# A change to a kernel

A Trainium2 kernel in raw Bass. Each change is traced through the code before it is run; then its result is given, and at the end why.

## The inputs

From the reference program:

~~~python
kernel_name = 'mk_recurrent_d1_jaxref_r8_7a787b'
_drawn_inputs = setup_inputs
def setup_inputs(seed: int=0):
    np.random.seed(seed)
    _w = jnp.asarray
    def _L0_attn_setup():
        import jax, jax.numpy as jnp
        import numpy as np
        NUM_HEADS = 1
        LN_EPS = 1e-05
        key = jax.random.key(seed)
        ks = jax.random.split(key, 4)
        B, L, D = (8, 512, 128)
        x = jax.random.normal(ks[0], (B, L, D), dtype=jnp.float32)
        qkv_w = jax.random.normal(ks[1], (3 * D, D), dtype=jnp.float32) * np.float32(np.sqrt(1.0 / D))
        qkv_b = jnp.zeros((3 * D,), dtype=jnp.float32)
        proj_w = jax.random.normal(ks[2], (D, D), dtype=jnp.float32) * np.float32(np.sqrt(1.0 / D))
        proj_b = jnp.zeros((D,), dtype=jnp.float32)
        return {'x': x, 'norm_w': jnp.ones((D,), dtype=jnp.float32), 'norm_b': jnp.zeros((D,), dtype=jnp.float32), 'qkv_w': qkv_w, 'qkv_b': qkv_b, 'proj_w': proj_w, 'proj_b': proj_b}
    _L0_attn_in = _L0_attn_setup()
    def _L0_ffn_setup():
        import jax, jax.numpy as jnp
        import numpy as np
        TOP_K = 8
        key = jax.random.key(seed)
        ks = jax.random.split(key, 5)
        B, S, H = (2, 256, 128)
        E, F = (16, 352)
        return {'hidden_states': jax.random.normal(ks[0], (B, S, H), dtype=jnp.float32), 'router_w': jax.random.normal(ks[1], (E, H), dtype=jnp.float32) * (1.0 / np.sqrt(H)), 'gate_w': jax.random.normal(ks[2], (E, F, H), dtype=jnp.float32) * (1.0 / np.sqrt(H)), 'up_w': jax.random.normal(ks[3], (E, F, H), dtype=jnp.float32) * (1.0 / np.sqrt(H)), 'down_w': jax.random.normal(ks[4], (E, H, F), dtype=jnp.float32) * (1.0 / np.sqrt(F))}
    _L0_ffn_in = _L0_ffn_setup()
    _d = {'L0_attn_x': _L0_attn_in['x'], 'L0_attn_norm_w': _L0_attn_in['norm_w'], 'L0_attn_norm_b': _L0_attn_in['norm_b'], 'L0_attn_qkv_w': _L0_attn_in['qkv_w'], 'L0_attn_qkv_b': _L0_attn_in['qkv_b'], 'L0_attn_proj_w': _L0_attn_in['proj_w'], 'L0_attn_proj_b': _L0_attn_in['proj_b'], 'L0_ffn_router_w': _L0_ffn_in['router_w'], 'L0_ffn_gate_w': _L0_ffn_in['gate_w'], 'L0_ffn_up_w': _L0_ffn_in['up_w'], 'L0_ffn_down_w': _L0_ffn_in['down_w']}
    _x0 = _d['L0_attn_x']
    _d['L0_attn_x'] = jax.random.normal(jax.random.fold_in(jax.random.key(seed), 1), (4, 512, 128), dtype=_x0.dtype)
    del _x0
    return _d
def setup_inputs(seed=0):
    import zlib
    import numpy as np
    out = dict(_drawn_inputs(seed))
    spreads = {'L0_attn_norm_w': (1.0, 0.2),
     'L0_attn_norm_b': (0.0, 0.393),
     'L0_attn_qkv_b': (0.0, 0.351),
     'L0_attn_proj_b': (0.0, 0.561)}
    factors = {}
    for name, (base, spread) in spreads.items():
        noise = np.random.default_rng([zlib.crc32(name.encode()), seed]).standard_normal(out[name].shape)
        drawn = base * np.exp(spread * noise) if base else spread * noise
        out[name] = jnp.asarray(drawn.astype(out[name].dtype))
    for name, factor in factors.items():
        out[name] = (out[name] * factor).astype(out[name].dtype)
    return out
~~~

## The kernel

This version passes the check below.

~~~python
from contextlib import ExitStack
import concourse.bass as bass
from concourse import mybir
F32 = mybir.dt.float32
F32R = mybir.dt.float32r
ALU = mybir.AluOpType
ACT = mybir.ActivationFunctionType
AX_X = mybir.AxisListType.X
P = 128
LN_EPS = 1e-5
TOP_K = 8
LAG = 4
G_RING = 2
U_RING = 4
S_RING = 3
H_RING = 4
ROUND_LAG = 2
CHUNK = 2
STAGES = 3
WARM_UP = 14
AHEAD = 4
NEG = -3.4028235e38
def block_pattern(n, per_expert):
    out, f = [], n * P
    while f < (n + 1) * P:
        e = f // per_expert
        end = min((e + 1) * per_expert, (n + 1) * P)
        out.append((e, f - n * P, end - n * P))
        f = end
    return out
def gated_block(nc, x, columns, rows, routerT, w_all, dense_dram, out):
    B, L, D = x.shape
    E = routerT.shape[1]
    NB = w_all.shape[1]
    FE = NB * P // E
    CH = L // P
    NCHUNK = NB // CHUNK
    SCALE = float(L) ** -0.5
    assert D == P and L == 512 and NB % CHUNK == 0 and E * CH <= P
    patterns, pattern_of = [], []
    for n in range(NB):
        cut = block_pattern(n, FE)
        if not patterns or patterns[-1] != cut:
            patterns.append(cut)
        pattern_of.append(len(patterns) - 1)
    last_block = [max(n for n in range(NB) if pattern_of[n] == q) for q in range(len(patterns))]
    SLOTS = 4
    assert len(patterns) % SLOTS == 0
    def loads(q):
        return 16 * sum(len(patterns[k]) for k in range(q % SLOTS, q + 1, SLOTS))
    def prev(n, depth):
        if n >= depth:
            return 0, n - depth
        return -1, max(m for m in range(NB) if m % depth == n % depth)
    with ExitStack() as ctx:
        def sb(name, shape, dt=F32):
            return ctx.enter_context(nc.sbuf_tensor(name, shape, dt))
        def sem(name):
            return ctx.enter_context(nc.semaphore(name))
        psum = ctx.enter_context(nc.psum_tensor("psum", [P, 8, 512], F32))
        gate_ps = [psum[:, r, :] for r in range(G_RING)]
        up_ps = [psum[:, G_RING + r, :] for r in range(U_RING)]
        ffn_ps = psum[:, 6, :]
        misc = psum[:, 7, :]
        bias_ps = up_ps[U_RING - 1]
        w_hi = sb("w_hi", [P, NB, 3, P], F32R)
        w_lo = sb("w_lo", [P, NB, 3, P], F32R)
        xT_hi = sb("xT_hi", [P, B * L], F32R)
        xT_lo = sb("xT_lo", [P, B * L], F32R)
        xn = sb("xn", [P, B * CH, D])
        route = sb("route", [P, SLOTS, L])
        s_buf = sb("s_buf", [P, S_RING, L])
        h_hi = sb("h_hi", [P, H_RING, L], F32R)
        h_lo = sb("h_lo", [P, H_RING, L], F32R)
        stage = sb("stage", [P, STAGES, CHUNK * 3 * P])
        tail = stage[:, :, :].rearrange("p s n -> p (s n)")
        assert STAGES * CHUNK * 3 * P >= 3 * L
        yT = tail[:, 0:L]
        o_sb = tail[:, L:2 * L].rearrange("p (j d) -> p j d", j=CH)
        x_again = tail[:, 2 * L:3 * L].rearrange("p (j d) -> p j d", j=CH)
        col_sb = sb("col_sb", [P, columns.shape[1]])
        wqkv_raw = col_sb[:, 0:3 * D]
        wqkT = col_sb[:, 0:2 * D]
        wv_n = col_sb[:, 3 * D:4 * D]
        proj_sb = col_sb[:, 4 * D:5 * D]
        nw_col, nb_col, bv_col = (col_sb[:, 5 * D + i:5 * D + i + 1] for i in range(3))
        row_sb = sb("row_sb", [P, rows.shape[1]])
        nw_bc, bk_bc, pb_bc = row_sb[:, 0:D], row_sb[:, 2 * D:3 * D], row_sb[:, 4 * D:5 * D]
        bq_row = row_sb[0:1, D:2 * D]
        nb_bc = sb("nb_bc", [P, P])
        bv_bc = sb("bv_bc", [P, P])
        ident = sb("ident", [P, P])
        bkL_row = sb("bkL_row", [1, D])
        r_row = sb("r_row", [1, D])
        rt_raw = sb("rt_raw", [P, E])
        rt_hi = sb("rt_hi", [P, E], F32R)
        rt_lo = sb("rt_lo", [P, E], F32R)
        stats = sb("stats", [P, CH, 6])
        mv = sb("mv", [P, B * CH, 2])
        ve = sb("ve", [P, B * CH])
        mhalf = sb("mhalf", [P, B * CH])
        rstd = sb("rstd", [P, B * CH])
        r2 = sb("r2", [P, B * CH])
        r2_cur = sb("r2_cur", [P, CH])
        sm = sb("sm", [P, 4])
        rsum = sb("rsum", [P, 2 * 3 * CH])
        scratch = sb("scratch", [P, 4 * 129 + 2 * 130 + P])
        z = scratch[:, 0:CH * 129].rearrange("p (j d) -> p j d", j=CH)
        x_cur = scratch[:, 0:L]
        mat_a = scratch[:, 516:516 + 129]
        mat_b = scratch[:, 646:646 + D]
        out_bias = scratch[:, 776:776 + D]
        NR = 3 * CH
        lg = scratch[:, 0:NR * E].rearrange("p (j e) -> p j e", e=E)
        lr = scratch[:, NR * E:2 * NR * E].rearrange("p (j e) -> p j e", e=E)
        ex = scratch[:, 2 * NR * E:3 * NR * E].rearrange("p (j e) -> p j e", e=E)
        dense = scratch[:, 3 * NR * E:4 * NR * E].rearrange("p (b e j) -> p b e j", e=E, j=CH)
        top8 = scratch[:, 4 * NR * E:4 * NR * E + NR * 8].rearrange("p (j k) -> p j k", k=8)
        denseT = scratch[0:E * CH, 0:3 * P]
        s_x = [sem(f"s_x{b}") for b in range(B)]
        s_const = sem("s_const")
        s_rtc = sem("s_rtc")
        s_wload = [sem(f"s_wload{i}") for i in range(STAGES)]
        s_whi, s_wlo_dve, s_wlo_pool = sem("s_whi"), sem("s_wlo_dve"), sem("s_wlo_pool")
        s_pattern = sem("s_pattern")
        s_route = [sem(f"s_route{i}") for i in range(SLOTS)]
        s_xagain, s_out = sem("s_xagain"), sem("s_out")
        s_ident = sem("s_ident")
        s_dve = sem("s_dve")
        s_pool = sem("s_pool")
        s_var, s_rstd, s_ln, s_r2 = sem("s_var"), sem("s_rstd"), sem("s_ln"), sem("s_r2")
        s_xpose, s_xhi, s_xlo = sem("s_xpose"), sem("s_xhi"), sem("s_xlo")
        s_rt = sem("s_rt")
        s_logit, s_lcopy, s_lmax, s_lexp = sem("s_logit"), sem("s_lcopy"), sem("s_lmax"), sem("s_lexp")
        s_dense, s_dT, s_dTcopy, s_dram = sem("s_dense"), sem("s_dT"), sem("s_dTcopy"), sem("s_dram")
        s_gate, s_up, s_down = sem("s_gate"), sem("s_up"), sem("s_down")
        s_silu, s_weighted, s_h, s_hhi, s_hlo = (sem("s_silu"), sem("s_weighted"), sem("s_h"), sem("s_hhi"),
                                                 sem("s_hlo"))
        s_nb, s_bias, s_attw = sem("s_nb"), sem("s_bias"), sem("s_attw")
        s_z, s_G, s_Gc, s_X, s_Xc, s_S = sem("s_z"), sem("s_G"), sem("s_Gc"), sem("s_X"), sem("s_Xc"), sem("s_S")
        s_smax, s_exp, s_w, s_M, s_Mc, s_P, s_Pc = (sem("s_smax"), sem("s_exp"), sem("s_w"), sem("s_M"),
                                                    sem("s_Mc"), sem("s_P"), sem("s_Pc"))
        s_obias = sem("s_obias")
        s_xcur, s_base, s_U, s_attn = sem("s_xcur"), sem("s_base"), sem("s_U"), sem("s_attn")
        s_y, s_yT, s_comb, s_res = sem("s_y"), sem("s_yT"), sem("s_comb"), sem("s_res")
        N_CONST = 2
        ATT0, ATT = 30, 10
        x_v = x.rearrange("b (p j) d -> b p j d", j=CH)
        out_v = out.rearrange("b (p j) d -> b p j d", j=CH)
        w_v = w_all.rearrange("p n k m -> p (n k m)")
        w_hi_v = w_hi[:, :, :, :].rearrange("p n k m -> p (n k m)")
        w_lo_v = w_lo[:, :, :, :].rearrange("p n k m -> p (n k m)")
        CW = CHUNK * 3 * P
        def by_pool(c):
            return c % 3 == 1
        def chunk_at(n):
            c = n // CHUNK + AHEAD - 1
            return c if n % CHUNK == 0 and AHEAD <= c < NCHUNK else -1
        def wait_split(eng, c):
            own = by_pool(c)
            eng.wait_ge(s_wlo_pool if own else s_wlo_dve, sum(by_pool(k) == own for k in range(c + 1)))
        def split_lo(eng, c):
            eng.wait_ge(s_whi, c + 1)
            eng.tensor_tensor(w_lo_v[:, c * CW:(c + 1) * CW], stage[:, c % STAGES, :],
                              w_hi_v[:, c * CW:(c + 1) * CW].bitcast(F32), ALU.subtract
                              ).then_inc(s_wlo_pool if by_pool(c) else s_wlo_dve, 1)
        def tile_cols(buf, t):
            return buf[:, bass.ds(t * L, L)]
        def store_dense(eng, first):
            eng.wait_ge(s_dTcopy, 1 if first else 2)
            lo, hi = (0, 1) if first else (1, B)
            dst = dense_dram.rearrange("(b e) (j p) -> (e j) b p", b=B, j=CH)[:, lo:hi, :]
            eng.dma_start(dst, denseT[:, 0:(hi - lo) * P].rearrange("q (b p) -> q b p", p=P)).then_inc(s_dram, 16)
        block = ctx.enter_context(nc.Block())
        @block.sync
        def _(sp):
            def load_weights(c):
                if c >= STAGES:
                    wait_split(sp, c - STAGES)
                sp.dma_start(stage[:, c % STAGES, :], w_v[:, c * CW:(c + 1) * CW]).then_inc(s_wload[c % STAGES], 16)
            def load_pattern(t, q, first):
                slot = q % SLOTS
                if q == (1 if first else 0):
                    sp.wait_ge(s_dram, 16 if first else 32)
                if q >= SLOTS:
                    sp.wait_ge(s_weighted, t * NB + last_block[q - SLOTS] + 1)
                elif not first:
                    sp.wait_ge(s_weighted, t * NB + (last_block[q - SLOTS + len(patterns)] + 1 - NB))
                for e, a, b in patterns[q]:
                    src = dense_dram[bass.ds(t * E + e, 1), :].broadcast_to([b - a, L])
                    sp.dma_start(route[a:b, slot, :], src).then_inc(s_route[slot], 16)
            sp.dma_start(xn[:, 0:CH, :], x_v[0]).then_inc(s_x[0], 16)
            load_weights(0)
            for b in range(1, B):
                if b < STAGES:
                    load_weights(b)
                sp.dma_start(xn[:, b * CH:(b + 1) * CH, :], x_v[b]).then_inc(s_x[b], 16)
            assert B >= STAGES
            for c in range(STAGES, AHEAD + 1):
                load_weights(c)
            store_dense(sp, True)
            load_weights(AHEAD + 1)
            for q in range(1, SLOTS):
                load_pattern(0, q, True)
            for n in range(NB):
                if n % CHUNK == 0 and n // CHUNK + AHEAD + 2 < NCHUNK:
                    load_weights(n // CHUNK + AHEAD + 2)
                for q in range(SLOTS, len(patterns)):
                    if last_block[q - SLOTS] == n:
                        load_pattern(0, q, True)
            with sp.Fori(1, B) as t:
                for q in range(len(patterns)):
                    load_pattern(t, q, False)
        @block.tensor
        def _(pe):
            def product(dst, lhi, llo, rhi, rlo, start, stop):
                nc.tensor.matmul(dst, lhi, rhi, start=start, stop=False)
                nc.tensor.matmul(dst, lhi, rlo, start=False, stop=False)
                return nc.tensor.matmul(dst, llo, rhi, start=False, stop=stop)
            def first_pattern():
                pe.wait_ge(s_dTcopy, 1)
                for j in range(CH):
                    last = nc.tensor.matmul(misc[:, j * P:(j + 1) * P],
                                            ident[0:E * CH, j:j + 1].broadcast_to([E * CH, P]), denseT[:, 0:P],
                                            start=True, stop=True)
                last.then_inc(s_pattern, 1)
            def gate_up(t, n, first):
                if first and n % CHUNK == 0:
                    wait_split(pe, n // CHUNK)
                xh, xl = tile_cols(xT_hi, t), tile_cols(xT_lo, t)
                dt, m = prev(n, G_RING)
                if not (first and dt < 0):
                    pe.wait_ge(s_silu, t * NB + (dt * NB + m + 1))
                product(gate_ps[n % G_RING], w_hi[:, n, 0, :], w_lo[:, n, 0, :], xh, xl, True, True).then_inc(s_gate, 1)
                if first and n == 1:
                    first_pattern()
                dt, m = prev(n, U_RING)
                if not (first and dt < 0):
                    pe.wait_ge(s_hlo, t * NB + (dt * NB + m + 1))
                product(up_ps[n % U_RING], w_hi[:, n, 1, :], w_lo[:, n, 1, :], xh, xl, True, True).then_inc(s_up, 1)
            def down(t, m, first):
                if m == 0 and not first:
                    pe.wait_ge(s_y, t)
                pe.wait_ge(s_hlo, t * NB + m + 1)
                product(ffn_ps, w_hi[:, m, 2, :], w_lo[:, m, 2, :], h_hi[:, m % H_RING, :], h_lo[:, m % H_RING, :],
                        m == 0, m == NB - 1).then_inc(s_down, 1)
            def transpose_x(b):
                pe.wait_ge(s_ln, b + 1)
                for j in range(CH):
                    last = nc.tensor.transpose(misc[:, j * P:(j + 1) * P], xn[:, b * CH + j, :], ident[:, :])
                last.then_inc(s_xpose, 1)
            def router(b):
                pe.wait_ge(s_xlo, b + 1)
                if b == 0:
                    pe.wait_ge(s_rt, 2)
                for j in range(CH):
                    c = slice((b * CH + j) * P, (b * CH + j + 1) * P)
                    last = product(misc[:, j * E:(j + 1) * E], xT_hi[:, c], xT_lo[:, c], rt_hi[:, :], rt_lo[:, :],
                                   True, True)
                last.then_inc(s_logit, 1)
            def dense_transpose(first):
                pe.wait_ge(s_dense, 1 if first else 2)
                for k in range(1 if first else B - 1):
                    last = nc.tensor.transpose(misc[0:E * CH, k * P:(k + 1) * P],
                                               dense[:, k, :, :].rearrange("p e j -> p (e j)"), ident[:, :])
                last.then_inc(s_dT, 1)
            def bias_products():
                pe.wait_ge(s_const, 16 * N_CONST)
                pe.wait_ge(s_nb, 1)
                nc.tensor.matmul(bias_ps[0:1, 0:2 * D], nb_col, wqkv_raw[:, 0:2 * D], start=True, stop=True)
                nc.tensor.matmul(bias_ps[:, 2 * D:3 * D], nb_bc[:, :], wqkv_raw[:, D:2 * D], start=True, stop=True)
                nc.tensor.matmul(bias_ps[:, 3 * D:4 * D], wqkv_raw[:, 2 * D:3 * D], nb_bc[:, :], start=True,
                                 stop=True).then_inc(s_bias, 1)
            def att_gram(t):
                pe.wait_ge(s_z, 2 * t + 2)
                for j in range(CH):
                    last = nc.tensor.matmul(misc[:, 0:D + 1], z[:, j, 0:D], z[:, j, 0:D + 1], start=(j == 0),
                                            stop=(j == CH - 1))
                last.then_inc(s_G, 1)
            def att_keys(t):
                pe.wait_ge(s_Gc, t + 1)
                nc.tensor.matmul(misc[:, 0:D], mat_a[:, 0:D], wqkT[:, D:2 * D], start=True, stop=True)
                nc.tensor.matmul(misc[0:1, D:2 * D], mat_a[:, D:D + 1], wqkT[:, D:2 * D], start=True,
                                 stop=True).then_inc(s_X, 1)
            def att_scores(t):
                pe.wait_ge(s_Xc, 2 * t + 2)
                nc.tensor.matmul(misc[:, 0:D], wqkT[:, 0:D], mat_b, start=True, stop=False)
                nc.tensor.matmul(misc[:, 0:D], bq_row, r_row[0:1, :], start=False,
                                 stop=True).then_inc(s_S, 1)
            def att_mix(t):
                pe.wait_ge(s_w, t + 1)
                nc.tensor.matmul(misc[:, 0:D], mat_a[:, 0:D], proj_sb[:, :], start=True, stop=True).then_inc(s_M, 1)
            def att_fold(t):
                pe.wait_ge(s_Mc, t + 1)
                nc.tensor.matmul(misc[:, 0:D], wv_n[:, :], mat_b, start=True, stop=True)
                nc.tensor.matmul(misc[:, D:2 * D], bv_bc[:, :], mat_b, start=True, stop=True).then_inc(s_P, 1)
            def att_out(t):
                pe.wait_ge(s_Pc, t + 1)
                pe.wait_ge(s_obias, t + 1)
                pe.wait_ge(s_xcur, t + 1)
                for j in range(CH):
                    last = nc.tensor.matmul(misc[:, j * D:(j + 1) * D], x_cur[:, j * P:(j + 1) * P], mat_a[:, 0:D],
                                            start=True, stop=True)
                last.then_inc(s_U, 1)
            def attention(t, n, n0):
                if n == n0:
                    att_gram(t)
                if n == n0 + 2:
                    att_keys(t)
                if n == n0 + 4:
                    att_scores(t)
                if n == n0 + 9:
                    att_mix(t)
                if n == n0 + 11:
                    att_fold(t)
                if n == n0 + 13:
                    att_out(t)
            def final_transpose(t1):
                pe.wait_ge(s_y, t1)
                pe.wait_ge(s_attn, t1)
                for j in range(CH):
                    last = nc.tensor.transpose(misc[:, j * P:(j + 1) * P], yT[:, j * P:(j + 1) * P], ident[:, :])
                last.then_inc(s_yT, 1)
            pe.wait_ge(s_ident, 1)
            for _ in range(WARM_UP):
                nc.tensor.matmul(bias_ps[:, 0:P], ident[:, :], ident[:, :], start=True, stop=True)
            transpose_x(0)
            router(0)
            bias_products()
            for n in range(NB):
                if n == U_RING - 1:
                    pe.wait_ge(s_attw, 5)
                gate_up(0, n, True)
                if n >= LAG:
                    down(0, n - LAG, True)
                if n == 0:
                    pe.wait_ge(s_lcopy, 1)
                    dense_transpose(True)
                if n == 3:
                    pe.wait_ge(s_route[0], 16)
                if n in (8, 13):
                    pe.wait_ge(s_lcopy, n // 5 + 1)
                if n in (3, 8, 13):
                    transpose_x(n // 5 + 1)
                if n in (6, 11, 16):
                    router(n // 5)
                if n == 25:
                    pe.wait_ge(s_lcopy, B)
                    dense_transpose(False)
                if n == ATT0:
                    pe.wait_ge(s_dTcopy, 2)
                attention(0, n, ATT0)
            with pe.Fori(1, B) as t:
                for n in range(NB):
                    gate_up(t, n, False)
                    if n < LAG:
                        down(t - 1, NB + n - LAG, False)
                    else:
                        down(t, n - LAG, False)
                    if n == LAG + 1:
                        final_transpose(t)
                    if n == ATT:
                        pe.wait_ge(s_comb, t)
                    attention(t, n, ATT)
            for m in range(NB - LAG, NB):
                down(B - 1, m, False)
            final_transpose(B)
        @block.scalar
        def _(act):
            def split_hi(c):
                act.wait_ge(s_wload[c % STAGES], 16 * (c // STAGES + 1))
                nc.scalar.copy(w_hi_v[:, c * CW:(c + 1) * CW], stage[:, c % STAGES, :]).then_inc(s_whi, 1)
            def silu(t, n, first):
                dt, m = prev(n, S_RING)
                if not (first and dt < 0):
                    act.wait_ge(s_h, t * NB + (dt * NB + m + 1))
                act.wait_ge(s_gate, t * NB + n + 1)
                nc.scalar.activation(s_buf[:, n % S_RING, :], gate_ps[n % G_RING], ACT.Silu).then_inc(s_silu, 1)
            def round_h(t, m, first):
                dt, k = prev(m, H_RING)
                if not (first and dt < 0):
                    act.wait_ge(s_down, t * NB + (dt * NB + k + 1))
                act.wait_ge(s_h, t * NB + m + 1)
                nc.scalar.copy(h_hi[:, m % H_RING, :], up_ps[m % U_RING]).then_inc(s_hhi, 1)
            def round_x(b):
                act.wait_ge(s_xpose, b + 1)
                nc.scalar.copy(xT_hi[:, b * L:(b + 1) * L], misc).then_inc(s_xhi, 1)
            def router_exp(first):
                act.wait_ge(s_lmax, 1 if first else 2)
                k = CH if first else NR
                nc.scalar.activation(ex[:, 0:k, :], ex[:, 0:k, :], ACT.Exp).then_inc(s_lexp, 1)
            def copy_logits(b):
                k = max(b - 1, 0) * CH
                if b == 1:
                    act.wait_ge(s_dram, 16)
                act.wait_ge(s_logit, b + 1)
                nc.scalar.copy(lg[:, k:k + CH, :], misc[:, 0:CH * E].rearrange("p (j e) -> p j e", e=E)
                               ).then_inc(s_lcopy, 1)
            def copy_denseT(first):
                k = 1 if first else B - 1
                act.wait_ge(s_dT, 1 if first else 2)
                nc.scalar.copy(denseT[:, 0:k * P], misc[0:E * CH, 0:k * P]).then_inc(s_dTcopy, 1)
            def copy_pattern():
                act.wait_ge(s_pattern, 1)
                nc.scalar.copy(route[:, 0, :], misc).then_inc(s_route[0], 16)
            def att_copy_gram(t):
                act.wait_ge(s_G, t + 1)
                nc.scalar.copy(mat_a, misc[:, 0:D + 1]).then_inc(s_Gc, 1)
            def att_copy_mix(t):
                act.wait_ge(s_M, t + 1)
                nc.scalar.copy(mat_b, misc[:, 0:D]).then_inc(s_Mc, 1)
            def att_copy_fold(t):
                act.wait_ge(s_obias, t + 1)
                nc.scalar.copy(mat_a[:, 0:D], misc[:, 0:D]).then_inc(s_Pc, 1)
            def att_exp(t):
                act.wait_ge(s_smax, t + 1)
                nc.scalar.activation(mat_a[:, 0:D], misc[:, 0:D], ACT.Exp, bias=sm[:, 1:2], scale=SCALE,
                                     accum_out=sm[:, 2:3]).then_inc(s_exp, 1)
            def ffn_silu(t1):
                act.wait_ge(s_down, t1 * NB)
                nc.scalar.activation(yT, ffn_ps, ACT.Silu).then_inc(s_y, 1)
            def load_again(t):
                act.dma_start(x_again, x_v[bass.ds(t, 1)].rearrange("b p j d -> (b p) j d")).then_inc(s_xagain, 16)
            def store(t):
                act.wait_ge(s_res, t + 1)
                act.dma_start(out_v[bass.ds(t, 1)].rearrange("b p j d -> (b p) j d"), o_sb).then_inc(s_out, 16)
            def attention(t, n, n0):
                if n == n0 + 1:
                    att_copy_gram(t)
                if n == n0 + 6:
                    att_exp(t)
                if n == n0 + 10:
                    att_copy_mix(t)
                if n == n0 + 12:
                    att_copy_fold(t)
            act.dma_start(rt_raw[:, :], routerT).then_inc(s_rtc, 16)
            act.dma_start(col_sb[:, :], columns).then_inc(s_const, 16)
            act.dma_start(row_sb[:, :], rows.broadcast_to([P, rows.shape[1]])).then_inc(s_const, 16)
            nc.scalar.preload_act_table(ACT.Exp)
            split_hi(0)
            round_x(0)
            split_hi(1)
            copy_logits(0)
            split_hi(2)
            router_exp(True)
            silu(0, 0, True)
            copy_denseT(True)
            silu(0, 1, True)
            copy_pattern()
            split_hi(3)
            for n in range(NB):
                if n > 1:
                    silu(0, n, True)
                if n >= ROUND_LAG:
                    round_h(0, n - ROUND_LAG, True)
                c = chunk_at(n)
                if c >= 0:
                    split_hi(c)
                if n in (4, 9, 14):
                    round_x(n // 5 + 1)
                if n in (7, 12, 17):
                    copy_logits(n // 5)
                if n == 20:
                    router_exp(False)
                if n == 26:
                    copy_denseT(False)
                    store_dense(act, False)
                attention(0, n, ATT0)
            wait_split(act, NCHUNK - 1)
            wait_split(act, NCHUNK - 2)
            wait_split(act, NCHUNK - 3)
            load_again(0)
            with act.Fori(1, B) as t:
                for n in range(NB):
                    if n == LAG:
                        ffn_silu(t)
                    silu(t, n, False)
                    if n < ROUND_LAG:
                        round_h(t - 1, NB + n - ROUND_LAG, False)
                    else:
                        round_h(t, n - ROUND_LAG, False)
                    attention(t, n, ATT)
                    if n == LAG + 4:
                        store(t - 1)
                    if n == LAG + 9:
                        act.wait_ge(s_out, 16 * t)
                        load_again(t)
            for m in range(NB - ROUND_LAG, NB):
                round_h(B - 1, m, False)
            ffn_silu(B)
            store(B - 1)
            act.wait_ge(s_out, 16 * B)
        @block.gpsimd
        def _(pool):
            count = [0]
            def step(ins):
                count[0] += 1
                ins.then_inc(s_pool, 1)
                pool.wait_ge(s_pool, count[0])
            def weigh(t, n, first):
                q = pattern_of[n]
                if n == 0 or pattern_of[n - 1] != q:
                    all_loads = loads(len(patterns) - SLOTS + q % SLOTS)
                    pool.wait_ge(s_route[q % SLOTS], t * all_loads + loads(q))
                pool.wait_ge(s_silu, t * NB + n + 1)
                s = s_buf[:, n % S_RING, :]
                nc.gpsimd.tensor_tensor(s, s, route[:, q % SLOTS, :], ALU.mult).then_inc(s_weighted, 1)
            def inverse_root(b):
                c = slice(b * CH, (b + 1) * CH)
                pool.wait_ge(s_var, b + 1)
                nc.gpsimd.tensor_tensor(rstd[:, c], ve[:, c], mhalf[:, c], ALU.pow).then_inc(s_rstd, 1)
            def second_root(b):
                c = slice(b * CH, (b + 1) * CH)
                pool.wait_ge(s_rstd, b + 1)
                step(nc.gpsimd.tensor_tensor(r2[:, c], mv[:, c, 1], rstd[:, c], ALU.mult))
                step(nc.gpsimd.tensor_tensor(r2[:, c], r2[:, c], rstd[:, c], ALU.mult))
                step(nc.gpsimd.tensor_scalar(r2[:, c], r2[:, c], LN_EPS, None, ALU.add))
                nc.gpsimd.tensor_tensor(r2[:, c], r2[:, c], mhalf[:, c], ALU.pow).then_inc(s_r2, 1)
            step(nc.gpsimd.memset(ident[:, :], 0.0))
            nc.gpsimd.affine_select(out=ident[:, :], in_=ident[:, :], compare_op=ALU.not_equal, fill=1.0, base=0,
                                    pattern=[[-1, P]], channel_multiplier=1).then_inc(s_ident, 1)
            step(nc.gpsimd.memset(mhalf[:, :], -0.5))
            inverse_root(0)
            inverse_root(1)
            split_lo(pool, 1)
            pool.wait_ge(s_const, 16 * N_CONST)
            nc.gpsimd.tensor_tensor(wv_n, wv_n, nw_bc, ALU.mult).then_inc(s_attw, 1)
            for n in range(NB):
                c = chunk_at(n)
                weigh(0, n, True)
                if c >= 0 and by_pool(c):
                    split_lo(pool, c)
                if n in (4, 6):
                    inverse_root(n // 2)
                if n in (5, 11, 17, 23):
                    second_root(n // 6)
            with pool.Fori(1, B) as t:
                for n in range(NB):
                    weigh(t, n, False)
        @block.vector
        def _(dve):
            count = [0]
            def step(ins):
                count[0] += 1
                ins.then_inc(s_dve, 1)
                dve.wait_ge(s_dve, count[0])
            def ln_stats(b):
                dve.wait_ge(s_x[b], 16)
                for j in range(CH):
                    last = nc.vector.bn_stats(stats[:, j, :], xn[:, b * CH + j, :])
                step(last)
                for j in range(CH):
                    last = nc.vector.bn_aggr(mv[:, b * CH + j, :], stats[:, j, :])
                step(last)
                c = slice(b * CH, (b + 1) * CH)
                nc.vector.tensor_scalar(ve[:, c], mv[:, c, 1], LN_EPS, None, ALU.add).then_inc(s_var, 1)
            def ln_apply(b):
                dve.wait_ge(s_rstd, b + 1)
                for j in range(b * CH, (b + 1) * CH):
                    last = nc.vector.tensor_scalar(xn[:, j, :], xn[:, j, :], mv[:, j, 0:1], rstd[:, j:j + 1],
                                                   ALU.subtract, ALU.mult)
                last.then_inc(s_ln, 1)
            def split_x(b):
                dve.wait_ge(s_xhi, b + 1)
                c = slice(b * L, (b + 1) * L)
                nc.vector.tensor_tensor(xT_lo[:, c], misc, xT_hi[:, c].bitcast(F32), ALU.subtract).then_inc(s_xlo, 1)
            def pick_top(k0, k):
                for j in range(k0, k0 + k):
                    last = nc.vector.max(top8[:, j, :], lg[:, j, :])
                step(last)
                for j in range(k0, k0 + k):
                    last = nc.vector.match_replace(lr[:, j, :], top8[:, j, :], lg[:, j, :], NEG)
                step(last)
            def shift_logits(k):
                nc.vector.tensor_tensor(ex[:, 0:k, :], lg[:, 0:k, :], top8[:, 0:k, 0:1].broadcast_to([P, k, E]),
                                        ALU.subtract).then_inc(s_lmax, 1)
            def mark_chosen(k):
                step(nc.vector.tensor_tensor(lr[:, 0:k, :], lr[:, 0:k, :], lg[:, 0:k, :], ALU.not_equal))
            def sum_chosen(first):
                k = CH if first else NR
                dve.wait_ge(s_lexp, 1 if first else 2)
                step(nc.vector.tensor_tensor(ex[:, 0:k, :], ex[:, 0:k, :], lr[:, 0:k, :], ALU.mult))
                step(nc.vector.tensor_reduce(rsum[:, 0:k], ex[:, 0:k, :], AX_X, ALU.add))
                step(nc.vector.reciprocal(rsum[:, NR:NR + k], rsum[:, 0:k]))
            def dense_weights(first):
                k = CH if first else NR
                for b in range(k // CH):
                    j = slice(b * CH, (b + 1) * CH)
                    last = nc.vector.tensor_tensor(
                        dense[:, b, :, :].rearrange("p e j -> p j e"), ex[:, j, :],
                        rsum[:, NR + b * CH:NR + (b + 1) * CH].unsqueeze(2).broadcast_to([P, CH, E]), ALU.mult)
                last.then_inc(s_dense, 1)
            def hidden(t, n):
                dve.wait_ge(s_up, t * NB + n + 1)
                dve.wait_ge(s_weighted, t * NB + n + 1)
                nc.vector.tensor_tensor(up_ps[n % U_RING], s_buf[:, n % S_RING, :], up_ps[n % U_RING],
                                        ALU.mult).then_inc(s_h, 1)
            def split_h(t, m):
                dve.wait_ge(s_hhi, t * NB + m + 1)
                nc.vector.tensor_tensor(h_lo[:, m % H_RING, :], up_ps[m % U_RING], h_hi[:, m % H_RING, :].bitcast(F32),
                                        ALU.subtract).then_inc(s_hlo, 1)
            def spread_norm_b():
                dve.wait_ge(s_const, 16 * N_CONST)
                step(nc.vector.memset(nb_bc[:, :], 1.0))
                nc.vector.tensor_scalar(nb_bc[:, :], nb_bc[:, :], nb_col, None, ALU.mult).then_inc(s_nb, 1)
            def fold_norm():
                dve.wait_ge(s_bias, 1)
                nc.vector.tensor_scalar(wqkT, wqkT, nw_col, None, ALU.mult).then_inc(s_attw, 1)
                step(nc.vector.tensor_tensor(bkL_row[:, :], bias_ps[0:1, D:2 * D], bk_bc[0:1, :], ALU.add))
                step(nc.vector.tensor_scalar(bkL_row[:, :], bkL_row[:, :], float(L), None, ALU.mult))
                nc.vector.tensor_tensor(bq_row, bias_ps[0:1, 0:D], bq_row, ALU.add).then_inc(s_attw, 1)
                nc.vector.tensor_tensor(bk_bc, bias_ps[:, 2 * D:3 * D], bk_bc, ALU.add).then_inc(s_attw, 1)
                nc.vector.tensor_scalar(bv_bc[:, :], bias_ps[:, 3 * D:4 * D], bv_col, None, ALU.add).then_inc(s_attw, 1)
            def att_copy_keys(t):
                dve.wait_ge(s_X, t + 1)
                nc.vector.scalar_tensor_tensor(out=mat_b, in0=bk_bc, scalar=mat_a[:, D:D + 1],
                                               in1=misc[:, 0:D], op0=ALU.mult, op1=ALU.add).then_inc(s_Xc, 1)
                nc.vector.tensor_tensor(r_row[:, :], misc[0:1, D:2 * D], bkL_row[:, :], ALU.add).then_inc(s_Xc, 1)
            def att_max(t, t2):
                dve.wait_ge(s_S, t + 1)
                nc.vector.tensor_reduce(sm[:, 0:1], misc[:, 0:D], AX_X, ALU.max).then_inc(s_dve, 1)
                dve.wait_ge(s_dve, t2 + 2)
                nc.vector.tensor_scalar(sm[:, 1:2], sm[:, 0:1], -SCALE, None, ALU.mult).then_inc(s_smax, 1)
            def att_normalise(t, t2):
                dve.wait_ge(s_exp, t + 1)
                nc.vector.reciprocal(sm[:, 3:4], sm[:, 2:3]).then_inc(s_dve, 1)
                dve.wait_ge(s_dve, t2 + 3)
                nc.vector.tensor_scalar(mat_a[:, 0:D], mat_a[:, 0:D], sm[:, 3:4], None, ALU.mult).then_inc(s_w, 1)
            def att_bias(t):
                dve.wait_ge(s_P, t + 1)
                nc.vector.tensor_tensor(out_bias, misc[:, D:2 * D], pb_bc, ALU.add).then_inc(s_obias, 1)
                v = xn[:, bass.ds(t * CH, CH), :]
                dve.wait_ge(s_obias, t + 1)
                nc.vector.tensor_tensor(v, v, out_bias.unsqueeze(1).broadcast_to([P, CH, D]),
                                        ALU.add).then_inc(s_base, 1)
            def att_finish(t):
                dve.wait_ge(s_U, t + 1)
                dve.wait_ge(s_base, t + 1)
                for j in range(CH):
                    v = xn[:, bass.ds(t * CH + j, 1), :].rearrange("p o d -> p (o d)")
                    last = nc.vector.scalar_tensor_tensor(out=v, in0=misc[:, j * D:(j + 1) * D],
                                                          scalar=r2_cur[:, j:j + 1], in1=v, op0=ALU.mult, op1=ALU.add)
                last.then_inc(s_attn, 1)
            def make_z(t, t2):
                nc.vector.tensor_copy(r2_cur[:, :], r2[:, bass.ds(t * CH, CH)]).then_inc(s_dve, 1)
                nc.vector.memset(z[:, :, D:D + 1], 1.0).then_inc(s_z, 1)
                dve.wait_ge(s_dve, t2 + 1)
                nc.vector.tensor_tensor(z[:, :, 0:D], xn[:, bass.ds(t * CH, CH), :],
                                        r2_cur[:, :].unsqueeze(2).broadcast_to([P, CH, D]), ALU.mult).then_inc(s_z, 1)
            def make_x_cur(t):
                nc.vector.tensor_tensor(x_cur, tile_cols(xT_hi, t).bitcast(F32), tile_cols(xT_lo, t).bitcast(F32),
                                        ALU.add).then_inc(s_xcur, 1)
            def attention(t, t3, n, n0):
                if n == n0 - 2:
                    make_z(t, t3)
                if n == n0 + 1:
                    dve.wait_ge(s_G, t + 1)
                    make_x_cur(t)
                if n == n0 + 2:
                    att_copy_keys(t)
                if n == n0 + 4:
                    att_max(t, t3)
                if n == n0 + 7:
                    att_normalise(t, t3)
                if n == n0 + 11:
                    att_bias(t)
                if n == n0 + 13:
                    att_finish(t)
            def combine(t):
                dve.wait_ge(s_yT, t + 1)
                dve.wait_ge(s_xagain, 16 * t + 16)
                nc.vector.tensor_tensor(o_sb, misc.rearrange("p (j d) -> p j d", j=CH),
                                        xn[:, bass.ds(t * CH, CH), :], ALU.mult).then_inc(s_comb, 1)
                dve.wait_ge(s_comb, t + 1)
                nc.vector.tensor_tensor(o_sb, o_sb, x_again, ALU.add).then_inc(s_res, 1)
            dve.wait_ge(s_rtc, 16)
            nc.vector.tensor_copy(rt_hi[:, :], rt_raw[:, :]).then_inc(s_rt, 1)
            dve.wait_ge(s_rt, 1)
            nc.vector.tensor_tensor(rt_lo[:, :], rt_raw[:, :], rt_hi[:, :].bitcast(F32),
                                    ALU.subtract).then_inc(s_rt, 1)
            ln_stats(0)
            ln_apply(0)
            split_lo(dve, 0)
            spread_norm_b()
            split_x(0)
            ln_stats(1)
            dve.wait_ge(s_lcopy, 1)
            pick_top(0, CH)
            shift_logits(CH)
            mark_chosen(CH)
            sum_chosen(True)
            dense_weights(True)
            fold_norm()
            ln_apply(1)
            split_lo(dve, 2)
            ln_stats(2)
            for n in range(NB):
                c = chunk_at(n)
                if n >= ROUND_LAG:
                    split_h(0, n - ROUND_LAG)
                hidden(0, n)
                if c >= 0 and not by_pool(c):
                    split_lo(dve, c)
                if n == 2:
                    split_lo(dve, 3)
                if n == 0:
                    ln_stats(3)
                if n in (5, 8):
                    ln_apply(n // 4 + 1)
                if n in (4, 9, 14):
                    split_x(n // 5 + 1)
                if n in (9, 14, 18):
                    dve.wait_ge(s_lcopy, n // 4)
                    pick_top((n // 4 - 2) * CH, CH)
                if n == 18:
                    shift_logits(NR)
                if n == 19:
                    mark_chosen(NR)
                if n == 22:
                    sum_chosen(False)
                if n == 23:
                    dense_weights(False)
                if n == ATT0 - 2:
                    dve.wait_ge(s_r2, B)
                    dve.wait_ge(s_dram, 32)
                attention(0, count[0], n, ATT0)
            base = count[0]
            with dve.Fori(1, B) as t:
                for n in range(NB):
                    if n < ROUND_LAG:
                        split_h(t - 1, NB + n - ROUND_LAG)
                    else:
                        split_h(t, n - ROUND_LAG)
                    hidden(t, n)
                    if n == LAG + 1:
                        combine(t - 1)
                    attention(t, t * 3 + base, n, ATT)
            for m in range(NB - ROUND_LAG, NB):
                split_h(B - 1, m)
            combine(B - 1)
def kernel(L0_attn_x, L0_attn_norm_w, L0_attn_norm_b, L0_attn_qkv_w, L0_attn_qkv_b, L0_attn_proj_w, L0_attn_proj_b,
           L0_ffn_router_w, L0_ffn_gate_w, L0_ffn_up_w, L0_ffn_down_w):
    import numpy as np
    import concourse.bacc as bacc
    from concourse.bass_utils import run_bass_kernel_spmd
    x = np.asarray(L0_attn_x)
    B, L, D = x.shape
    qkv_w = np.asarray(L0_attn_qkv_w)
    E, F, H = L0_ffn_gate_w.shape
    NB = E * F // P
    gate = np.asarray(L0_ffn_gate_w).reshape(NB, P, H).transpose(2, 0, 1)
    up = np.asarray(L0_ffn_up_w).reshape(NB, P, H).transpose(2, 0, 1)
    down = np.asarray(L0_ffn_down_w).transpose(0, 2, 1).reshape(NB, P, H).transpose(1, 0, 2)
    norm_w, norm_b, qkv_b, proj_b = (np.asarray(v) for v in (L0_attn_norm_w, L0_attn_norm_b, L0_attn_qkv_b,
                                                             L0_attn_proj_b))
    arrays = {
        "x": x,
        "columns": np.concatenate([qkv_w.T, qkv_w[2 * D:], np.asarray(L0_attn_proj_w).T, norm_w[:, None],
                                   norm_b[:, None], qkv_b[2 * D:, None]], axis=1),
        "rows": np.concatenate([norm_w, qkv_b, proj_b])[None, :],
        "routerT": np.asarray(L0_ffn_router_w).T, "w_all": np.stack([gate, up, down], axis=2),
    }
    arrays = {k: np.ascontiguousarray(v) for k, v in arrays.items()}
    nc = bacc.Bacc("TRN2", target_bir_lowering=False, num_devices=1)
    args = [nc.dram_tensor(k, v.shape, F32, kind="ExternalInput").ap() for k, v in arrays.items()]
    dense = nc.dram_tensor("dense_w", (B * E, L), F32, kind="Internal").ap()
    out = nc.dram_tensor("out", (B, L, D), F32, kind="ExternalOutput").ap()
    gated_block(nc, *args, dense, out)
    r = run_bass_kernel_spmd(nc, [arrays], core_ids=[0])
    return r.results[0]["out"]
~~~

## The check

Each version is built for the chip and then run in the instruction-level simulator with its race detector on. The run must end, and the outputs must be finite and agree with the reference within bounds. A version can fail by a data race, a semaphore race, a deadlock, NaN or inf, wrong values, a read of memory that it has not written, or a refusal by the build. The simulator fills memory that was never written with NaN and refuses most reads of bytes that still belong to an earlier tile.

## Change 1, to the kernel above

~~~diff
--- before.py
+++ after.py
@@ -164,6 +164,8 @@
             eng.tensor_tensor(w_lo_v[:, c * CW:(c + 1) * CW], stage[:, c % STAGES, :],
                               w_hi_v[:, c * CW:(c + 1) * CW].bitcast(F32), ALU.subtract
                               ).then_inc(s_wlo_pool if by_pool(c) else s_wlo_dve, 1)
+        def half(k):
+            return slice(k * L // 2, (k + 1) * L // 2)
         def tile_cols(buf, t):
             return buf[:, bass.ds(t * L, L)]
         def store_dense(eng, first):
@@ -362,9 +364,20 @@
                     if n == ATT:
                         pe.wait_ge(s_comb, t)
                     attention(t, n, ATT)
-            for m in range(NB - LAG, NB):
+            for m in range(NB - LAG, NB - 1):
                 down(B - 1, m, False)
-            final_transpose(B)
+            m = NB - 1
+            for k in range(2):
+                c = half(k)
+                pe.wait_ge(s_hlo, B * NB + k)
+                product(ffn_ps[:, c], w_hi[:, m, 2, :], w_lo[:, m, 2, :], h_hi[:, m % H_RING, c],
+                        h_lo[:, m % H_RING, c], False, True).then_inc(s_down, 1)
+            pe.wait_ge(s_attn, B)
+            for k in range(2):
+                pe.wait_ge(s_y, B + k)
+                for j in range(k * CH // 2, (k + 1) * CH // 2):
+                    last = nc.tensor.transpose(misc[:, j * P:(j + 1) * P], yT[:, j * P:(j + 1) * P], ident[:, :])
+                last.then_inc(s_yT, 1)
         @block.scalar
         def _(act):
             def split_hi(c):
@@ -427,7 +440,7 @@
             def attention(t, n, n0):
                 if n == n0 + 1:
                     att_copy_gram(t)
-                if n == n0 + 6:
+                if n == n0 + 7:
                     att_exp(t)
                 if n == n0 + 10:
                     att_copy_mix(t)
@@ -485,11 +498,21 @@
                     if n == LAG + 9:
                         act.wait_ge(s_out, 16 * t)
                         load_again(t)
-            for m in range(NB - ROUND_LAG, NB):
+            for m in range(NB - ROUND_LAG, NB - 1):
                 round_h(B - 1, m, False)
-            ffn_silu(B)
-            store(B - 1)
-            act.wait_ge(s_out, 16 * B)
+            m = NB - 1
+            act.wait_ge(s_down, (B - 1) * NB + prev(m, H_RING)[1] + 1)
+            act.wait_ge(s_h, B * NB)
+            for k in range(2):
+                nc.scalar.copy(h_hi[:, m % H_RING, half(k)], up_ps[m % U_RING][:, half(k)]).then_inc(s_hhi, 1)
+            for k in range(2):
+                act.wait_ge(s_down, B * NB + k)
+                nc.scalar.activation(yT[:, half(k)], ffn_ps[:, half(k)], ACT.Silu).then_inc(s_y, 1)
+            for k in range(2):
+                act.wait_ge(s_res, B + k)
+                j = slice(k * CH // 2, (k + 1) * CH // 2)
+                act.dma_start(out_v[B - 1][:, j, :], o_sb[:, j, :]).then_inc(s_out, 16)
+            act.wait_ge(s_out, 16 * (B + 1))
         @block.gpsimd
         def _(pool):
             count = [0]
@@ -660,7 +683,7 @@
                     att_copy_keys(t)
                 if n == n0 + 4:
                     att_max(t, t3)
-                if n == n0 + 7:
+                if n == n0 + 8:
                     att_normalise(t, t3)
                 if n == n0 + 11:
                     att_bias(t)
@@ -735,9 +758,21 @@
                     if n == LAG + 1:
                         combine(t - 1)
                     attention(t, t * 3 + base, n, ATT)
-            for m in range(NB - ROUND_LAG, NB):
+            for m in range(NB - ROUND_LAG, NB - 1):
                 split_h(B - 1, m)
-            combine(B - 1)
+            m = NB - 1
+            for k in range(2):
+                dve.wait_ge(s_hhi, B * NB + k)
+                nc.vector.tensor_tensor(h_lo[:, m % H_RING, half(k)], up_ps[m % U_RING][:, half(k)],
+                                        h_hi[:, m % H_RING, half(k)].bitcast(F32), ALU.subtract).then_inc(s_hlo, 1)
+            dve.wait_ge(s_xagain, 16 * B)
+            for k in range(2):
+                dve.wait_ge(s_yT, B + k)
+                j = slice(k * CH // 2, (k + 1) * CH // 2)
+                nc.vector.tensor_tensor(o_sb[:, j, :], misc[:, half(k)].rearrange("p (j d) -> p j d", d=D),
+                                        xn[:, (B - 1) * CH:B * CH, :][:, j, :], ALU.mult).then_inc(s_comb, 1)
+                dve.wait_ge(s_comb, B + k)
+                nc.vector.tensor_tensor(o_sb[:, j, :], o_sb[:, j, :], x_again[:, j, :], ALU.add).then_inc(s_res, 1)
 def kernel(L0_attn_x, L0_attn_norm_w, L0_attn_norm_b, L0_attn_qkv_w, L0_attn_qkv_b, L0_attn_proj_w, L0_attn_proj_b,
            L0_ffn_router_w, L0_ffn_gate_w, L0_ffn_up_w, L0_ffn_down_w):
     import numpy as np
~~~

### Trace

1. The hunks, in order. L=512, CH=4, and NB = 16·352/128 = 44.
 - `half(k)` is new: columns 0:256 or 256:512.
 - PE tail: `down` stops at m=42. Block 43 becomes two half products into `ffn_ps` (bank 6), touching `s_hlo` and `s_down`. The final transposes into `misc` (bank 7) are split in two, touching `s_attn`, `s_y` and `s_yT`.
 - ACT attention: `att_exp` moves from n0+6 to n0+7, touching `misc`, `mat_a` and `sm`.
 - ACT tail: the last `round_h` becomes two copies from `up_ps[3]` (bank 5) to `h_hi`. Silu is in halves from `ffn_ps` to `yT`. Two output DMAs replace one, with `s_out`.
 - DVE attention: `att_normalise` moves from n0+7 to n0+8.
 - DVE tail: the last `split_h` is in halves from bank 5, and the final combine is in halves from bank 7.

2. Does the moved attention work deadlock? In ACT iteration n0+7, `att_exp` waits on `s_smax`, produced in DVE iteration n0+4. That DVE work needs weights and up products up to n0+4, which ACT silus already issued. `att_normalise`, in DVE iteration n0+8, follows `hidden(n0+8)`. That needs silu(n0+8), which ACT issues right after `att_exp`, gated by `s_h` for block n0+5. PE meets `pe.wait_ge(s_w, t + 1)` only at n0+9, after gate and up n0+8 and n0+9 are issued. Its `gate_up(n0+9)` needs silu(n0+7) and the split of n0+5, neither of which needs `s_w`. No cycle closes.

3. Is `misc` or `mat_a` overwritten in the longer interval? The scores are written at n0+4. The next write of bank 7 is `att_mix`, behind `s_w`, hence behind `s_exp`. `mat_a` is next written by `att_copy_fold` at n0+12. The first pass has no other `misc` user after n=30, because `dense_transpose(False)` is at n=25. The `s_dve` counts keep their order: copy, max, reciprocal, at t2+1, t2+2, t2+3.

4. Tail semaphore numbers, B=4, B·NB=176.
 - `s_hhi` and `s_hlo` reach 175 after block 42, then 176 and 177 for the halves. The waits `B * NB + k` are 176 and 177.
 - `s_down` is 175 after block 42, then 176 and 177. The ACT waits are 176 and 177.
 - `s_y` and `s_yT` are 3 after the loop, then 4 and 5. The waits are `B + k`.
 - `s_comb` and `s_res` are 3, then 4 and 5. `s_xagain` is 64 after `load_again(3)`, as the wait asks.
 - `s_out` is 48 after three stores, which ACT has waited for at n=13, then +32 = 80 = 16·5. Only the full total is waited on, so the shared count misleads nobody.
 - The ACT wait on `s_down` before the copies is 132+39+1 = 172, the product of block 39, the last reader of `h_hi` slot 3.

5. Do the half products still accumulate? Block 0 of t=3 ran with start=True over all 512 columns of bank 6. Blocks 1 to 42 add. The halves pass start=False, so no bits are cleared, and on hardware each half adds its own three products. The value is unchanged. Stop has no effect on hardware by the Trainium skill's PSUM page.

6. Shapes and legality. `misc[:, half(k)]` with d=128 gives [128, 2, 128], matching `o_sb[:, j, :]`, `x_again[:, j, :]` and `xn[:, 12:16, :][:, j, :]`. `out_v[3][:, j, :]` is [128, 2, 128]. Transposes j=0,1 use `yT` columns 0:256, which silu k=0 wrote, and j=2,3 wait for `s_y` ≥ 5. The DVE subtraction has one PSUM input. Nothing in these shapes is illegal.

7. First new bank sharing: bank 5. ACT issues
 `nc.scalar.copy(h_hi[:, m % H_RING, half(k)], up_ps[m % U_RING][:, half(k)]).then_inc(s_hhi, 1)`
 for k=0 and then k=1 with no wait between. m=43, so `up_ps[3]` is `psum[:, 5, :]`. After k=0 `s_hhi` is 176. DVE passes `dve.wait_ge(s_hhi, B * NB + k)` at k=0 and reads `up_ps[3][:, 0:256]`. Does anything hold ACT's k=1 read, columns 256:512 of that bank, away from it? ACT's preceding waits are `s_down` ≥ 172 and `s_h` ≥ 176, both passed. DVE's wait is on k=0 only. The two reads are unordered and start close together. The Trainium skill's PSUM page counts this as a collision: any two engines on one bank and quadrant, disjoint columns and read with read included. Separate columns therefore do not close it.

8. Second: bank 6. After product k=0, `s_down` is 176, and ACT passes `act.wait_ge(s_down, B * NB + k)` and reads `ffn_ps[:, 0:256]`. PE's k=1 product writes `ffn_ps[:, 256:512]` after only `pe.wait_ge(s_hlo, B * NB + k)`, which is 177. Is there an edge from the Silu to that product? Its increment is `s_y`, and PE waits on `s_y` only later, before the transposes. Is there an edge from the product to the Silu? That would need `s_down` ≥ 177, and the first Silu asks for 176. Neither exists. Three matmuls of 256 columns and a 256-column ACTIVATE share bank 6 in all four quadrants: a PE write beside an ACT read.

9. Third: bank 7. DVE's first multiply waits `s_yT` ≥ 4 and reads `misc[:, 0:256]`. PE's second transpose pair writes `misc[:, 256:512]` once `s_y` ≥ 5. The second Silu follows the first on ACT with a wait only on `s_down` ≥ 177. Nothing orders the pair against DVE's read, so this is a third unguarded pair.

10. Did the passing code have such a pair already? At the fold, DVE reads `misc[:, D:2 * D]` and ACT reads `misc[:, 0:D]`. There `att_copy_fold` has `act.wait_ge(s_obias, t + 1)`, which puts ACT's read after DVE's. `round_x` and `split_x` are chained by `s_xhi` over whole tiles, and whole-tile `s_hhi` put every `split_h` after its `round_h`. The old tail read bank 6 only after `s_down` reached B·NB from the last full product. The halves remove exactly that ordering.

11. SBUF hazards in the tail. `yT` is rewritten after PE's transposes of t=3's loop trip, which precede PE's later downs. `o_sb` is rewritten after `s_xagain` ≥ 64, which follows `s_out` ≥ 48. `h_lo` slot 3 is rewritten after `s_hhi` ≥ 176, behind ACT's `s_down` wait. These close.

12. Weighing. Counts and shapes hold, the values hold on hardware, and no cycle of waits closes. The faults found are three unordered same-bank pairs. Bank 5 is met first (ACT read beside DVE read), then bank 6 (PE write beside ACT read, the firmest kind), then bank 7. No semaphore orders any of them on any schedule. What remains uncertain is whether the detector works per bank or only on overlapping bytes, since the columns in each pair are disjoint. A PSUM bank conflict is the forecast.

Verdict before the run: it fails with a data race (chance of passing: 24 in 100).

### Result

The version failed with a data race.

~~~text
PsumBankConflict: PSUM bank conflict (core 0): DVE READ(psum) and the earlier Activation READ(psum) both use PSUM bank 5, partitions 0-31, and nothing orders them: the earlier instruction is Activation instruction #418 and engine DVE is only synchronized with Activation instructions through #417.
Prior Instruction I-2519 : ACT TensorCopy out=[dt.float32r@h_hi_set+1792:[[2048, 128], [1, 256]]] in=[dt.float32@psum_set+2816:[[4096, 128], [1, 256]]]  update:S[s_hhi]++1
Current Instruction I-3809 : DVE TensorTensor wait:S[s_hhi]>=176 out=[dt.float32r@h_lo_set+1536:[[2048, 128], [1, 256]]] in=[dt.float32@psum_set+2560:[[4096, 128], [1, 256]], dt.float32@h_hi_set+1536:[[2048, 128], [1, 256]]] op=AluOpType.subtract  update:S[s_hlo]++1
~~~

## Why change 1 failed

Another version passed the same check. Against the failing version:

~~~diff
--- before.py
+++ after.py
@@ -62,6 +62,7 @@
         up_ps = [psum[:, G_RING + r, :] for r in range(U_RING)]
         ffn_ps = psum[:, 6, :]
         misc = psum[:, 7, :]
+        end_ps = [misc, gate_ps[0]]
         bias_ps = up_ps[U_RING - 1]
         w_hi = sb("w_hi", [P, NB, 3, P], F32R)
         w_lo = sb("w_lo", [P, NB, 3, P], F32R)
@@ -366,17 +367,18 @@
                     attention(t, n, ATT)
             for m in range(NB - LAG, NB - 1):
                 down(B - 1, m, False)
-            m = NB - 1
-            for k in range(2):
-                c = half(k)
-                pe.wait_ge(s_hlo, B * NB + k)
-                product(ffn_ps[:, c], w_hi[:, m, 2, :], w_lo[:, m, 2, :], h_hi[:, m % H_RING, c],
-                        h_lo[:, m % H_RING, c], False, True).then_inc(s_down, 1)
+            m, slot = NB - 1, (NB - 1) % H_RING
+            pe.wait_ge(s_hhi, B * NB)
+            nc.tensor.matmul(ffn_ps, w_hi[:, m, 2, :], h_hi[:, slot, :], start=False, stop=False)
+            nc.tensor.matmul(ffn_ps, w_lo[:, m, 2, :], h_hi[:, slot, :], start=False, stop=False)
+            pe.wait_ge(s_hlo, B * NB)
+            nc.tensor.matmul(ffn_ps, w_hi[:, m, 2, :], h_lo[:, slot, :], start=False, stop=True).then_inc(s_down, 1)
             pe.wait_ge(s_attn, B)
             for k in range(2):
                 pe.wait_ge(s_y, B + k)
-                for j in range(k * CH // 2, (k + 1) * CH // 2):
-                    last = nc.tensor.transpose(misc[:, j * P:(j + 1) * P], yT[:, j * P:(j + 1) * P], ident[:, :])
+                for j in range(CH // 2):
+                    last = nc.tensor.transpose(end_ps[k][:, j * P:(j + 1) * P], yT[:, half(k)][:, j * P:(j + 1) * P],
+                                               ident[:, :])
                 last.then_inc(s_yT, 1)
         @block.scalar
         def _(act):
@@ -498,15 +500,10 @@
                     if n == LAG + 9:
                         act.wait_ge(s_out, 16 * t)
                         load_again(t)
-            for m in range(NB - ROUND_LAG, NB - 1):
+            for m in range(NB - ROUND_LAG, NB):
                 round_h(B - 1, m, False)
-            m = NB - 1
-            act.wait_ge(s_down, (B - 1) * NB + prev(m, H_RING)[1] + 1)
-            act.wait_ge(s_h, B * NB)
+            act.wait_ge(s_down, B * NB)
             for k in range(2):
-                nc.scalar.copy(h_hi[:, m % H_RING, half(k)], up_ps[m % U_RING][:, half(k)]).then_inc(s_hhi, 1)
-            for k in range(2):
-                act.wait_ge(s_down, B * NB + k)
                 nc.scalar.activation(yT[:, half(k)], ffn_ps[:, half(k)], ACT.Silu).then_inc(s_y, 1)
             for k in range(2):
                 act.wait_ge(s_res, B + k)
@@ -758,18 +755,13 @@
                     if n == LAG + 1:
                         combine(t - 1)
                     attention(t, t * 3 + base, n, ATT)
-            for m in range(NB - ROUND_LAG, NB - 1):
+            for m in range(NB - ROUND_LAG, NB):
                 split_h(B - 1, m)
-            m = NB - 1
-            for k in range(2):
-                dve.wait_ge(s_hhi, B * NB + k)
-                nc.vector.tensor_tensor(h_lo[:, m % H_RING, half(k)], up_ps[m % U_RING][:, half(k)],
-                                        h_hi[:, m % H_RING, half(k)].bitcast(F32), ALU.subtract).then_inc(s_hlo, 1)
             dve.wait_ge(s_xagain, 16 * B)
             for k in range(2):
                 dve.wait_ge(s_yT, B + k)
                 j = slice(k * CH // 2, (k + 1) * CH // 2)
-                nc.vector.tensor_tensor(o_sb[:, j, :], misc[:, half(k)].rearrange("p (j d) -> p j d", d=D),
+                nc.vector.tensor_tensor(o_sb[:, j, :], end_ps[k][:, 0:L // 2].rearrange("p (j d) -> p j d", d=D),
                                         xn[:, (B - 1) * CH:B * CH, :][:, j, :], ALU.mult).then_inc(s_comb, 1)
                 dve.wait_ge(s_comb, B + k)
                 nc.vector.tensor_tensor(o_sb[:, j, :], o_sb[:, j, :], x_again[:, j, :], ALU.add).then_inc(s_res, 1)
~~~

In the failing tail, ACT issues two copies with no wait between them: `nc.scalar.copy(h_hi[:, m % H_RING, half(k)], up_ps[m % U_RING][:, half(k)])`. With m = 43, `up_ps[3]` is `psum[:, 5, :]`, so both read bank 5. The first raises `s_hhi` from 175 to 176. DVE's k=0 subtraction waits for exactly 176 (`B * NB + k`) and reads columns 0:256 (offset 2560). ACT #418 reads columns 256:512 (offset 2816). DVE is synchronized only through #417, so nothing orders the two reads.

The rule comes from the message and the Trainium skill's PSUM page: two engines on one bank and quadrant conflict, even read with read and on disjoint columns.

The repair returns block 43 to whole `round_h` and `split_h`, so `s_hhi` reaches 176 only after ACT's only read. That cures the fault. `act.wait_ge(s_down, B * NB)` after one whole accumulation removes the bank 6 pair, and `end_ps = [misc, gate_ps[0]]` puts the second transposes in bank 0.

A chip would likely be harmed: the page measured ScalarE-read with VectorE-read raising `PSUM_COLLISION` and mostly returning wrong data. This kernel on a chip was not run.

The trace in hindsight. Step 7 decided it: bank 5, the unordered k=1 copy, and DVE's wait on 176 match the message. Step 3 is false in "`mat_a` is next written by `att_copy_fold` at n0+12": after `att_exp` the next write is `att_normalise`, now at n0+8, behind `s_exp`; the conclusion is unaffected. The recounted 172, 176, 177, 64 and 80 hold. The result settles step 12's doubt: the detector works on banks and does not need overlapping bytes. The bank 6 and bank 7 pairs of steps 8 and 9 were not reported, since the run stopped first; the passing version has neither. Step 10 names the protection in the older code correctly: whole-tile `s_hhi`. No step rested on left-out lines.

To carry over. When one PSUM tile's handoff between two engines is split into column halves with a semaphore count each, check whether the producer side's second half still touches the same bank while the consumer starts the first; disjoint columns do not separate them, a semaphore or another bank does.
